# Per-chunk schedule tables for the post-scan stage, and a half-by-half tail for the last chunk

A Trainium2 kernel in Tile, reviewed for correctness before it was run.

## The reference

~~~python
import numpy as np
import jax
import jax.numpy as jnp
def _softmax(x, axis=-1):
    return jax.nn.softmax(x, axis=axis)
def _gelu(x):
    return jax.nn.gelu(x, approximate=True)
def _silu(x):
    return jax.nn.silu(x)
def _sigmoid(x):
    return jax.nn.sigmoid(x)
def _layernorm(x, axis=-1, eps=1e-05):
    m = jnp.mean(x, axis=axis, keepdims=True)
    v = jnp.var(x, axis=axis, keepdims=True)
    return (x - m) / jnp.sqrt(v + eps)
def _scatter_add(tgt, idx, src, axis=0):
    return tgt.at[idx].add(src)
def _segment_sum(src, seg, n):
    return jax.ops.segment_sum(src, seg, n)
kernel_name = 'mk_seq_preln_d1_jaxref_r8_28c167'
def setup_inputs(seed: int=0):
    np.random.seed(seed)
    _w = jnp.asarray
    def _L0_attn_setup():
        import jax, jax.numpy as jnp
        import numpy as np
        D_MODEL = 256
        D_INNER = 256
        D_XB = 64
        D_STATE = 32
        DT_RANK = 128
        D_FF = 704
        BATCH = 2
        SEQ = 128
        EPS = 1e-05
        def _rmsnorm(x, w):
            var = jnp.mean(jnp.square(x), axis=-1, keepdims=True)
            return x * jax.lax.rsqrt(var + EPS) * w
        def _selective_scan(x, dt, A, B, C):
            b, l, g, p = x.shape
            n = A.shape[-1]
            def step(h, inp):
                x_t, dt_t, B_t, C_t = inp
                dA = jnp.exp(dt_t[..., None] * A)
                h = dA * h + (dt_t * x_t)[..., None] * B_t[:, :, None, :]
                y = jnp.einsum('bgpn,bgn->bgp', h, C_t)
                return (h, y)
            h0 = jnp.zeros((b, g, p, n), x.dtype)
            xs = tuple((jnp.moveaxis(a, 1, 0) for a in (x, dt, B, C)))
            _, ys = jax.lax.scan(step, h0, xs)
            return jnp.moveaxis(ys, 0, 1)
        def _mamba(u, in_proj_w, dt_proj_w, dt_proj_b, A_log, D_param, out_proj_w):
            b, l, _ = u.shape
            zxbcdt = u @ in_proj_w.T
            splits = np.cumsum([D_INNER, D_XB, D_XB, D_INNER]).tolist()
            z, x, Bc, Cc, dt_raw = jnp.split(zxbcdt, splits, axis=-1)
            dt = jax.nn.softplus(dt_raw @ dt_proj_w.T + dt_proj_b)
            g = D_INNER // D_STATE
            g_kv = D_XB // D_STATE
            rep = g // g_kv
            x = jnp.repeat(x.reshape(b, l, g_kv, D_STATE), rep, axis=2)
            Bm = jnp.repeat(Bc.reshape(b, l, g_kv, D_STATE), rep, axis=2)
            Cm = Cc.reshape(b, l, g, D_STATE)
            A = -jnp.exp(A_log).reshape(g, D_STATE, D_STATE)
            dt = dt.reshape(b, l, g, D_STATE)
            y = _selective_scan(x, dt, A, Bm, Cm).reshape(b, l, D_INNER)
            y = y + x.reshape(b, l, D_INNER) * D_param
            y = y * jax.nn.silu(z)
            return y @ out_proj_w.T
        def _forward(hidden_states, in_proj_w, dt_proj_w, dt_proj_b, A_log, D_param, out_proj_w, gate_w, up_w, down_w, norm1_w, norm2_w):
            h = hidden_states + _mamba(_rmsnorm(hidden_states, norm1_w), in_proj_w, dt_proj_w, dt_proj_b, A_log, D_param, out_proj_w)
            xn = _rmsnorm(h, norm2_w)
            mlp = jax.nn.silu(xn @ gate_w.T) * (xn @ up_w.T) @ down_w.T
            return h + mlp
        key = jax.random.key(seed)
        ks = jax.random.split(key, 8)
        s = lambda k, shape, scale=0.02: jax.random.normal(k, shape, jnp.float32) * scale
        proj_dim = 2 * D_INNER + 2 * D_XB + DT_RANK
        return {'hidden_states': jax.random.normal(ks[0], (BATCH, SEQ, D_MODEL), jnp.float32), 'in_proj_w': s(ks[1], (proj_dim, D_MODEL)), 'dt_proj_w': s(ks[2], (D_INNER, DT_RANK)), 'dt_proj_b': jnp.full((D_INNER,), -4.6, jnp.float32), 'A_log': jnp.log(jnp.tile(jnp.arange(1, D_STATE + 1, dtype=jnp.float32), (D_INNER, 1))), 'D_param': jnp.ones((D_INNER,), jnp.float32), 'out_proj_w': s(ks[3], (D_MODEL, D_INNER)), 'gate_w': s(ks[4], (D_FF, D_MODEL)), 'up_w': s(ks[5], (D_FF, D_MODEL)), 'down_w': s(ks[6], (D_MODEL, D_FF)), 'norm1_w': jnp.ones((D_MODEL,), jnp.float32), 'norm2_w': jnp.ones((D_MODEL,), jnp.float32)}
    _L0_attn_in = _L0_attn_setup()
    def _L0_ffn_setup():
        import jax, jax.numpy as jnp
        import numpy as np
        B, S, D, H = (4, 256, 256, 1024)
        def fwht(x):
            orig_shape = x.shape
            n = orig_shape[-1]
            x = x.reshape(-1, n)
            h = 1
            while h < n:
                xb = x.reshape(-1, n // (2 * h), 2, h)
                a = xb[:, :, 0, :]
                b = xb[:, :, 1, :]
                x = jnp.stack([a + b, a - b], axis=2).reshape(-1, n)
                h *= 2
            scale = jnp.asarray(1.0 / np.sqrt(n), dtype=x.dtype)
            return (x * scale).reshape(orig_shape)
        key = jax.random.key(seed)
        kx, k1, k2, k3 = jax.random.split(key, 4)
        x = jax.random.normal(kx, (B, S, D), dtype=jnp.float32)
        W1 = jax.random.normal(k1, (H, D), dtype=jnp.float32) * (1.0 / np.sqrt(D))
        W2 = jax.random.normal(k2, (D, H), dtype=jnp.float32) * (1.0 / np.sqrt(H))
        W3 = jax.random.normal(k3, (H, D), dtype=jnp.float32) * (1.0 / np.sqrt(D))
        return {'x': x, 'W1': W1, 'W2': W2, 'W3': W3}
    _L0_ffn_in = _L0_ffn_setup()
    _d = {'L0_attn_hidden_states': _L0_attn_in['hidden_states'], 'L0_attn_in_proj_w': _L0_attn_in['in_proj_w'], 'L0_attn_dt_proj_w': _L0_attn_in['dt_proj_w'], 'L0_attn_dt_proj_b': _L0_attn_in['dt_proj_b'], 'L0_attn_A_log': _L0_attn_in['A_log'], 'L0_attn_D_param': _L0_attn_in['D_param'], 'L0_attn_out_proj_w': _L0_attn_in['out_proj_w'], 'L0_attn_gate_w': _L0_attn_in['gate_w'], 'L0_attn_up_w': _L0_attn_in['up_w'], 'L0_attn_down_w': _L0_attn_in['down_w'], 'L0_attn_norm1_w': _L0_attn_in['norm1_w'], 'L0_attn_norm2_w': _L0_attn_in['norm2_w'], 'L0_ffn_W1': _L0_ffn_in['W1'], 'L0_ffn_W2': _L0_ffn_in['W2'], 'L0_ffn_W3': _L0_ffn_in['W3']}
    _x0 = _d['L0_attn_hidden_states']
    _d['L0_attn_hidden_states'] = jax.random.normal(jax.random.fold_in(jax.random.key(seed), 1), (4, 1024, 256), dtype=_x0.dtype)
    del _x0
    return _d
def reference(L0_attn_hidden_states, L0_attn_in_proj_w, L0_attn_dt_proj_w, L0_attn_dt_proj_b, L0_attn_A_log, L0_attn_D_param, L0_attn_out_proj_w, L0_attn_gate_w, L0_attn_up_w, L0_attn_down_w, L0_attn_norm1_w, L0_attn_norm2_w, L0_ffn_W1, L0_ffn_W2, L0_ffn_W3):
    def _L0_attn_ref(hidden_states, in_proj_w, dt_proj_w, dt_proj_b, A_log, D_param, out_proj_w, gate_w, up_w, down_w, norm1_w, norm2_w):
        import jax, jax.numpy as jnp
        import numpy as np
        D_MODEL = 256
        D_INNER = 256
        D_XB = 64
        D_STATE = 32
        DT_RANK = 128
        D_FF = 704
        BATCH = 2
        SEQ = 128
        EPS = 1e-05
        def _rmsnorm(x, w):
            var = jnp.mean(jnp.square(x), axis=-1, keepdims=True)
            return x * jax.lax.rsqrt(var + EPS) * w
        def _selective_scan(x, dt, A, B, C):
            b, l, g, p = x.shape
            n = A.shape[-1]
            def step(h, inp):
                x_t, dt_t, B_t, C_t = inp
                dA = jnp.exp(dt_t[..., None] * A)
                h = dA * h + (dt_t * x_t)[..., None] * B_t[:, :, None, :]
                y = jnp.einsum('bgpn,bgn->bgp', h, C_t)
                return (h, y)
            h0 = jnp.zeros((b, g, p, n), x.dtype)
            xs = tuple((jnp.moveaxis(a, 1, 0) for a in (x, dt, B, C)))
            _, ys = jax.lax.scan(step, h0, xs)
            return jnp.moveaxis(ys, 0, 1)
        def _mamba(u, in_proj_w, dt_proj_w, dt_proj_b, A_log, D_param, out_proj_w):
            b, l, _ = u.shape
            zxbcdt = u @ in_proj_w.T
            splits = np.cumsum([D_INNER, D_XB, D_XB, D_INNER]).tolist()
            z, x, Bc, Cc, dt_raw = jnp.split(zxbcdt, splits, axis=-1)
            dt = jax.nn.softplus(dt_raw @ dt_proj_w.T + dt_proj_b)
            g = D_INNER // D_STATE
            g_kv = D_XB // D_STATE
            rep = g // g_kv
            x = jnp.repeat(x.reshape(b, l, g_kv, D_STATE), rep, axis=2)
            Bm = jnp.repeat(Bc.reshape(b, l, g_kv, D_STATE), rep, axis=2)
            Cm = Cc.reshape(b, l, g, D_STATE)
            A = -jnp.exp(A_log).reshape(g, D_STATE, D_STATE)
            dt = dt.reshape(b, l, g, D_STATE)
            y = _selective_scan(x, dt, A, Bm, Cm).reshape(b, l, D_INNER)
            y = y + x.reshape(b, l, D_INNER) * D_param
            y = y * jax.nn.silu(z)
            return y @ out_proj_w.T
        def _forward(hidden_states, in_proj_w, dt_proj_w, dt_proj_b, A_log, D_param, out_proj_w, gate_w, up_w, down_w, norm1_w, norm2_w):
            h = hidden_states + _mamba(_rmsnorm(hidden_states, norm1_w), in_proj_w, dt_proj_w, dt_proj_b, A_log, D_param, out_proj_w)
            xn = _rmsnorm(h, norm2_w)
            mlp = jax.nn.silu(xn @ gate_w.T) * (xn @ up_w.T) @ down_w.T
            return h + mlp
        return _forward(hidden_states, in_proj_w, dt_proj_w, dt_proj_b, A_log, D_param, out_proj_w, gate_w, up_w, down_w, norm1_w, norm2_w)
    def _L0_ffn_ref(x, W1, W2, W3):
        import jax, jax.numpy as jnp
        import numpy as np
        B, S, D, H = (4, 256, 256, 1024)
        def fwht(x):
            orig_shape = x.shape
            n = orig_shape[-1]
            x = x.reshape(-1, n)
            h = 1
            while h < n:
                xb = x.reshape(-1, n // (2 * h), 2, h)
                a = xb[:, :, 0, :]
                b = xb[:, :, 1, :]
                x = jnp.stack([a + b, a - b], axis=2).reshape(-1, n)
                h *= 2
            scale = jnp.asarray(1.0 / np.sqrt(n), dtype=x.dtype)
            return (x * scale).reshape(orig_shape)
        up_gate = jnp.einsum('bsd,hd->bsh', x, W1)
        up_lin = jnp.einsum('bsd,hd->bsh', x, W3)
        hidden = jax.nn.silu(up_gate) * up_lin
        hidden = fwht(hidden)
        out = jnp.einsum('bsh,dh->bsd', hidden, W2)
        return out
    x = L0_attn_hidden_states
    x = x + _L0_attn_ref(_layernorm(x, axis=-1), L0_attn_in_proj_w, L0_attn_dt_proj_w, L0_attn_dt_proj_b, L0_attn_A_log, L0_attn_D_param, L0_attn_out_proj_w, L0_attn_gate_w, L0_attn_up_w, L0_attn_down_w, L0_attn_norm1_w, L0_attn_norm2_w)
    x = x + _L0_ffn_ref(_layernorm(x, axis=-1), L0_ffn_W1, L0_ffn_W2, L0_ffn_W3)
    return x
_drawn_inputs = setup_inputs
def setup_inputs(seed=0):
    import zlib
    import numpy as np
    out = dict(_drawn_inputs(seed))
    spreads = {'L0_attn_dt_proj_b': (-4.599999904632568, 0.6),
     'L0_attn_D_param': (1.0, 0.6),
     'L0_attn_norm1_w': (1.0, 0.6),
     'L0_attn_norm2_w': (1.0, 0.6)}
    factors = {'L0_attn_in_proj_w': 5.19,
     'L0_attn_dt_proj_w': 8.0,
     'L0_attn_A_log': 8.0,
     'L0_attn_out_proj_w': 4.884,
     'L0_attn_gate_w': 21.813,
     'L0_attn_up_w': 19.537,
     'L0_attn_down_w': 19.649,
     'L0_ffn_W1': 8.0,
     'L0_ffn_W2': 8.0,
     'L0_ffn_W3': 8.0}
    for name, (base, spread) in spreads.items():
        noise = np.random.default_rng([zlib.crc32(name.encode()), seed]).standard_normal(out[name].shape)
        drawn = base * np.exp(spread * noise) if base else spread * noise
        out[name] = jnp.asarray(drawn.astype(out[name].dtype))
    for name, factor in factors.items():
        out[name] = (out[name] * factor).astype(out[name].dtype)
    return out
~~~

## The kernel before

This version passed the check below.

~~~python
from collections import defaultdict
from contextlib import ExitStack
from functools import partial
import concourse.bass as bass
import concourse.tile as tile
from concourse import mybir
from concourse._compat import with_exitstack
F32 = mybir.dt.float32
AF = mybir.ActivationFunctionType
ALU = mybir.AluOpType
PSUM = bass.MemoryType.PSUM
DRAM = bass.MemoryType.DRAM
P = 128
BATCH, SEQ, DM = 4, 1024, 256
DFF = 704
HID = 1024
T = 512
TT = T // P
EPS = 1e-5
CZ, CXB, CC, CDT = 0, 256, 384, 640
@with_exitstack
def tile_block(ctx: ExitStack, tc: tile.TileContext, a, out):
    nc = tc.nc
    wp = ctx.enter_context(tc.tile_pool(name="w", bufs=1))
    p1 = ctx.enter_context(tc.tile_pool(name="p1", bufs=1))
    p2 = ctx.enter_context(tc.tile_pool(name="p2", bufs=2))
    p3 = ctx.enter_context(tc.tile_pool(name="p3", bufs=3))
    pda = ctx.enter_context(tc.tile_pool(name="pda", bufs=4))
    sm = ctx.enter_context(tc.tile_pool(name="sm", bufs=4))
    dr = ctx.enter_context(tc.tile_pool(name="dr", bufs=2, space=DRAM))
    ps_b = ctx.enter_context(tc.tile_pool(name="ps_b", bufs=1, space=PSUM))
    ps_x = ctx.enter_context(tc.tile_pool(name="ps_x", bufs=1, space=PSUM))
    ps_y = ctx.enter_context(tc.tile_pool(name="ps_y", bufs=1, space=PSUM))
    ps_m = ctx.enter_context(tc.tile_pool(name="ps_m", bufs=4, space=PSUM))
    ctx.enter_context(tc.manual_schedule())
    def dense_psum():
        return ps_m.tile([P, T], F32, tag="dense", name="dense")
    def load(name, shape, src, dtype=F32):
        t = wp.tile(shape, dtype, tag=name, name=name)
        nc.sync.dma_start(out=t, in_=src)
        return t
    def load_x(u):
        u["x"] = p3.tile([P, TT, DM], F32, tag="x", name="x")
        b, c = u["b"], u["c"]
        nc.sync.dma_start(
            out=u["x"], in_=a["x"][b, c * T : (c + 1) * T, :].rearrange("(t p) d -> p t d", p=P)
        )
    us = [{"b": b, "c": c} for b in range(BATCH) for c in range(SEQ // T)]
    load_x(us[0])
    ident = load("ident", [P, P], a["ident"])
    n1 = load("n1", [P, 2], a["n1"])
    win = load("win", [P, 2, 768], a["win"].rearrange("(k p) f -> p k f", p=P))
    dtw = load("dtw", [P, DM], a["dtw"])
    dtb = load("dtb", [P, 2], a["dtb"])
    nega = load("nega", [P, 64], a["alog"])
    n2 = load("n2", [P, 2], a["n2"])
    dpar = load("dpar", [P, 2], a["dpar"])
    rsel = load("rsel", [P, 8, 32], a["rsel"])
    mhalf = wp.tile([P, TT], F32, tag="mhalf", name="mhalf")
    nc.vector.memset(mhalf, -0.5)
    w2h = wp.tile([P, 8, DM], F32, tag="w2h", name="w2h")
    W = {}
    def load_weights():
        W["wo"] = load("wo", [P, 2, DM], a["wo"].rearrange("(k p) f -> p k f", p=P))
        W["wg"] = load("wg", [P, 2, DFF], a["wg"].rearrange("(k p) f -> p k f", p=P))
        W["wu"] = load("wu", [P, 2, DFF], a["wu"].rearrange("(k p) f -> p k f", p=P))
        wd = W["wd"] = wp.tile([P, 6, DM], F32, tag="wd", name="wd")
        nc.sync.dma_start(
            out=wd[:, 0:5, :], in_=a["wd"][0:640, :].rearrange("(k p) f -> p k f", p=P)
        )
        nc.sync.dma_start(out=wd[0:64, 5, :], in_=a["wd"][640:DFF, :])
        W["had"] = load("had", [P, P], a["had"])
        big = W["big"] = p1.tile([P, 8, T], F32, tag="big", name="w2big")
        nc.sync.dma_start(out=big[:, :, 0:DM], in_=a["w2"].rearrange("(k p) f -> p k f", p=P))
    def load_weights2():
        W["w1"] = load("w1", [P, 2, HID], a["w1"].rearrange("(k p) f -> p k f", p=P))
        W["w3"] = load("w3", [P, 2, HID], a["w3"].rearrange("(k p) f -> p k f", p=P))
    load_x(us[1])
    def scale_win():
        for k in range(2):
            nc.vector.tensor_scalar(win[:, k, :], win[:, k, :], n1[:, k : k + 1], None, ALU.mult)
    def scale_weights():
        wo, wg, wu = (W[n] for n in ("wo", "wg", "wu"))
        nc.vector.tensor_scalar(wo, wo, 0.5, None, ALU.mult)
        for k in range(2):
            nc.vector.tensor_scalar(wg[:, k, :], wg[:, k, :], n2[:, k : k + 1], None, ALU.mult)
            nc.vector.tensor_scalar(wu[:, k, :], wu[:, k, :], n2[:, k : k + 1], None, ALU.mult)
    def hadamard(step):
        big = W["big"]
        src, dst = big[:, :, 0:DM], big[:, :, DM:T]
        if step % 2:
            src, dst = dst, src
        h = 1 << step
        for lo in range(8):
            if lo & h:
                continue
            nc.gpsimd.tensor_tensor(dst[:, lo, :], src[:, lo, :], src[:, lo + h, :], ALU.add)
            nc.gpsimd.tensor_tensor(dst[:, lo + h, :], src[:, lo, :], src[:, lo + h, :], ALU.subtract)
    def hadamard_end(k):
        pw = dense_psum().rearrange("p (k d) -> p k d", k=2)
        for j in range(2):
            nc.tensor.matmul(
                pw[:, j, :], lhsT=W["had"], rhs=W["big"][:, k + j, DM:T], start=True, stop=True
            )
        nc.scalar.mul(w2h[:, k : k + 2, :], pw, 1.0 / 32.0)
    def row_stats(u, src, ts, centred=True):
        if 0 in ts:
            u["mv"] = sm.tile([P, 2, TT], F32, tag="mv", name="mv")
        for t in ts:
            junk = p1.tile([P, DM], F32, tag="junk", name="junk")
            nm, ms = u["mv"][:, 0, t : t + 1], u["mv"][:, 1, t : t + 1]
            if centred:
                nc.scalar.activation(
                    junk, src[:, t, :], AF.Identity, scale=-1.0 / (16 * DM), accum_out=nm
                )
            nc.scalar.activation(
                junk,
                src[:, t, :],
                AF.Square,
                bias=nm if centred else 0.0,
                scale=1.0 / 16,
                accum_out=ms,
            )
    def rsqrt_eps(dst, var):
        nc.gpsimd.tensor_scalar(dst, var, EPS, 1.0, ALU.add, ALU.mult)
        nc.gpsimd.tensor_tensor(dst, dst, mhalf, ALU.pow)
    def scaled_rows(dst, src, scale, bias, ts):
        for t in ts:
            nc.scalar.activation(
                dst[:, t, :],
                src[:, t, :],
                AF.Identity,
                bias=bias[:, t : t + 1] if bias is not None else 0.0,
                scale=scale[:, t : t + 1],
            )
    def transposes(u, src):
        u["pt"] = [dense_psum() for _ in range(2)]
        for k in range(2):
            for t in range(TT):
                nc.tensor.transpose(
                    u["pt"][k][:, t * P : (t + 1) * P], src[:, t, k * P : (k + 1) * P], ident
                )
    def transposed(u, name):
        u[name] = p3.tile([P, 2, T], F32, tag="T", name=name)
        for k in range(2):
            nc.scalar.copy(u[name][:, k, :], u["pt"][k])
    def project(w, col, n, src):
        dst = dense_psum()
        for k in range(2):
            nc.tensor.matmul(
                dst[:n],
                lhsT=w[:, k, col : col + n],
                rhs=src[:, k, :],
                start=(k == 0),
                stop=(k == 1),
            )
        return dst
    todo = defaultdict(lambda: defaultdict(list))
    def at(tick, lane, fn, *args):
        todo[tick][lane].append(partial(fn, *args))
    def run(tick, lane):
        for fn in todo[tick].pop(lane, ()):
            fn()
    def gated(tick, u, dst, wa, wb, chunks, src):
        g = [{} for _ in chunks]
        def pe(i, name, w):
            c, n = chunks[i]
            g[i][name] = project(W[w], c * P, n, u[src])
        def silus():
            for i, (_, n) in enumerate(chunks):
                g[i]["si"] = p3.tile([P, T], F32, tag="si", name="si")
                nc.scalar.activation(g[i]["si"][:n], g[i]["pg"][:n], AF.Silu)
        def up(i):
            n = chunks[i][1]
            g[i]["up"] = p3.tile([P, T], F32, tag="up", name="up")
            nc.scalar.copy(g[i]["up"][:n], g[i]["pu"][:n])
        def product(i):
            c, n = chunks[i]
            nc.gpsimd.tensor_tensor(u[dst][:n, c, :], g[i]["si"][:n], g[i]["up"][:n], ALU.mult)
        three = len(chunks) == 3
        steps = [(i, *s) for s in (("pg", wa), ("pu", wb)) for i in range(len(chunks))]
        for k, step in enumerate(steps):
            at(tick + k // 2, "PE", pe, *step)
        at(tick + 1, "ACTend" if three else "ACT", silus)
        at(tick + 2, "ACT", up, 0)
        for i in range(1, len(chunks)):
            at(tick + 2, "ACTend", up, i)
        at(tick + 2, "POOL", product, 0)
        for i in range(1, len(chunks)):
            at(tick + 3, "POOL", product, i)
    def add_rows(tick, u, lhs, rhs, per_tick, lane="PE"):
        po = {}
        def pe(t):
            if t % 2 == 0:
                po[t // 2] = dense_psum().rearrange("p (t d) -> p t d", t=2)
            left, right = lhs(), rhs()
            n = len(left)
            for k in range(n):
                nc.tensor.matmul(
                    po[t // 2][:, t % 2, :],
                    lhsT=left[k][:, t * P : (t + 1) * P],
                    rhs=right[k],
                    start=(k == 0),
                    stop=(k == n - 1),
                )
        def add(i):
            hr = u["hr"][:, 2 * i : 2 * i + 2, :]
            nc.vector.tensor_tensor(hr, hr, po[i], ALU.add)
        for t in range(TT):
            at(tick + t // per_tick, lane, pe, t)
            if t % 2:
                at(tick + t // per_tick + 1, "DVE", add, t // 2)
    def pre(u, H):
        s = {}
        def small():
            s["small"] = t = sm.tile([P, 4, TT], F32, tag="s", name="s")
            rr, nmr = t[:, 0, :], t[:, 1, :]
            nc.gpsimd.tensor_scalar(rr, u["mv"][:, 1, :], 1.0 + EPS, EPS * EPS, ALU.mult, ALU.add)
            nc.gpsimd.tensor_tensor(rr, rr, mhalf, ALU.pow)
            nc.gpsimd.tensor_tensor(nmr, u["mv"][:, 0, :], rr, ALU.mult)
            nc.gpsimd.tensor_scalar(nmr, nmr, 16.0, None, ALU.mult)
            s["rr"], s["nmr"] = rr, nmr
        def small_end():
            r1, nm1 = (s["small"][:, i, :] for i in (2, 3))
            rsqrt_eps(r1, u["mv"][:, 1, :])
            nc.gpsimd.tensor_tensor(nm1, u["mv"][:, 0, :], r1, ALU.mult)
            nc.gpsimd.tensor_scalar(nm1, nm1, 16.0, None, ALU.mult)
            u["r1"], u["nm1"] = r1, nm1
        def un(ts):
            if 0 in ts:
                s["un"] = p1.tile([P, TT, DM], F32, tag="tok", name="un")
            scaled_rows(s["un"], u["x"], s["rr"], s["nmr"], ts)
        def pe_x():
            s["px"] = project(win, CXB, P, u["ut"])
            s["pr"] = project(win, CDT, P, u["ut"])
        def act_x():
            s["xb"] = p2.tile([P, T], F32, tag="tmp", name="xb")
            nc.scalar.copy(s["xb"], s["px"])
            s["raw"] = p2.tile([P, T], F32, tag="tmp", name="raw")
            nc.scalar.copy(s["raw"], s["pr"])
        def dma_xb():
            u["xbd"] = dr.tile([P, T], F32, tag="xbd", name="xbd")
            nc.sync.dma_start(out=u["xbd"], in_=s["xb"])
        def dma_xr(kv):
            if kv == 0:
                u["xr"] = p2.tile([P, 2, T], F32, tag="xr", name="xr")
            for b in range(4):
                rows = u["xbd"][32 * kv + 8 * b : 32 * kv + 8 * b + 8, :]
                nc.sync.dma_start(
                    out=u["xr"][32 * b : 32 * b + 32, kv, :],
                    in_=rows.unsqueeze(0).broadcast_to([4, 8, T]),
                )
        def pe_dt():
            s["pv"] = [dense_psum() for _ in range(2)]
            for h in range(2):
                nc.tensor.matmul(
                    s["pv"][h], lhsT=dtw[:, h * P : (h + 1) * P], rhs=s["raw"], start=True, stop=True
                )
        def act_dt(h):
            if h == 0:
                for n in ("dt", "du"):
                    s[n] = [p2.tile([P, T], F32, tag=n, name=n) for _ in range(2)]
                u["dtd"] = dr.tile([2, 32, 4, T], F32, tag="dtd", name="dtd")
                u["ud"] = dr.tile([2, 32, 4, T], F32, tag="ud", name="ud")
            nc.scalar.activation(s["dt"][h], s["pv"][h], AF.Softplus, bias=dtb[:, h : h + 1])
        def dma_dt(h):
            nc.sync.dma_start(out=u["dtd"][h].rearrange("m b t -> b m t"), in_=s["dt"][h])
        def make_u(h, eng):
            eng.tensor_tensor(s["du"][h], s["dt"][h], u["xr"][:, h, :], ALU.mult)
        def dma_u(h):
            nc.sync.dma_start(out=u["ud"][h].rearrange("m b t -> b m t"), in_=s["du"][h])
        def pe_c(h):
            s["pc"] = project(win, CC + h * P, P, u["ut"])
        def act_c(h):
            if h == 0:
                u["cd"] = dr.tile([2, P, T], F32, tag="cd", name="cd")
            s["cc", h] = p2.tile([P, T], F32, tag="tmp", name="cc")
            nc.scalar.copy(s["cc", h], s["pc"])
        def dma_c(h):
            nc.sync.dma_start(out=u["cd"][h], in_=s["cc", h])
        def pe_z(h):
            s["pz"] = project(win, CZ + h * P, P, u["ut"])
        def act_z(h):
            if h == 0:
                u["zs"] = p2.tile([P, 2, T], F32, tag="zs", name="zs")
            nc.scalar.activation(u["zs"][:, h, :], s["pz"], AF.Tanh, scale=0.5)
        def dve_z(h):
            zs = u["zs"][:, h, :]
            nc.vector.scalar_tensor_tensor(zs, zs, 1.0, s["pz"], ALU.add, ALU.mult)
        if H == 0:
            at(-45, "ACT", row_stats, u, u["x"], range(TT))
            at(-39, "POOL", small)
            at(-37, "POOL", small_end)
            at(-32, "ACT", un, range(TT))
            at(-30, "PE", lambda: transposes(u, s["un"]))
            at(-30, "ACTend", transposed, u, "ut")
            at(-24, "PE", pe_x)
            at(-23, "ACT", act_x)
            at(-23, "SP", dma_xb)
            at(-22, "SP", dma_xr, 0)
            at(-16, "PE", pe_dt)
            at(-16, "PE", pe_c, 0)
            at(-15, "PE", pe_z, 0)
            at(-15, "ACT", act_dt, 0)
            at(-13, "DVE", make_u, 0, nc.vector)
            at(-13, "SP", dma_dt, 0)
            at(-13, "SP", dma_u, 0)
            at(-12, "ACT", act_c, 0)
            at(-12, "ACT", act_dt, 1)
            at(-12, "ACT", act_z, 0)
            at(-11, "DVE", dve_z, 0)
            at(-3, "SP", dma_c, 0)
            at(0, "SP", dma_xr, 1)
        else:
            if H > 32:
                at(H - 54, "SP", load_x, u)
            at(H - 45, "ACTend", lambda: row_stats(u, u["x"], (0, 1)))
            at(H - 43, "ACTend", lambda: row_stats(u, u["x"], (2, 3)))
            at(H - 39, "POOL", small)
            at(H - 37, "POOL", small_end)
            at(H - 32, "ACT", un, (0, 1))
            at(H - 31, "ACT", un, (2, 3))
            at(H - 30, "PE", lambda: transposes(u, s["un"]))
            at(H - 30, "ACTend", transposed, u, "ut")
            at(H - 24, "PE", pe_x)
            at(H - 23, "ACT", act_x)
            at(H - 22, "SP", dma_xb)
            at(H - 19, "SPend", dma_xr, 0)
            at(H - 17, "SPend", dma_xr, 1)
            at(H - 16, "PE", pe_dt)
            at(H - 16, "PE", pe_c, 0)
            at(H - 15, "PE", pe_z, 0)
            at(H - 15, "ACT", act_dt, 0)
            at(H - 15, "ACT", act_dt, 1)
            at(H - 14, "ACT", act_c, 0)
            at(H - 14, "ACT", act_z, 0)
            at(H - 13, "DVE", dve_z, 0)
            at(H - 13, "POOL", make_u, 0, nc.gpsimd)
            at(H - 13, "SPend", dma_dt, 0)
            at(H - 11, "SPend", dma_c, 0)
            at(H - 11, "SPend", dma_u, 0)
        at(H - 10, "PE", pe_c, 1)
        at(H - 9, "ACT", act_c, 1)
        at(H - 9, "PE", pe_z, 1)
        at(H - 8, "ACT", act_z, 1)
        at(H - 8, "DVE", dve_z, 1)
        at(H - 1, "SPend", dma_c, 1)
        at(H + 5, "SPend", dma_dt, 1)
        at(H + 5, "POOL", make_u, 1, nc.gpsimd)
        at(H + 7, "SPend", dma_u, 1)
    def post(u, E):
        s = {}
        def hr(ts):
            if 0 in ts:
                u["hr"] = p2.tile([P, TT, DM], F32, tag="hr", name="hr")
            scaled_rows(u["hr"], u["x"], u["r1"], u["nm1"], ts)
        def small2():
            t = sm.tile([P, 2, TT], F32, tag="s2", name="s2")
            r3 = t[:, 1, :]
            rsqrt_eps(r3, u["mv"][:, 1, :])
            s["r3"] = r3
        def small3():
            t = sm.tile([P, 2, TT], F32, tag="s2", name="s2")
            nm, r4 = t[:, 0, :], t[:, 1, :]
            nm16, var = u["mv"][:, 0, :], u["mv"][:, 1, :]
            rsqrt_eps(r4, var)
            nc.gpsimd.tensor_tensor(nm, nm16, r4, ALU.mult)
            nc.gpsimd.tensor_scalar(nm, nm, 16.0, None, ALU.mult)
            s["r4"], s["nm"] = r4, nm
        def hn(scale, bias):
            s["tok"] = p1.tile([P, TT, DM], F32, tag="tok", name="hn")
            scaled_rows(s["tok"], u["hr"], s[scale], s[bias] if bias else None, range(TT))
        def big(name):
            u[name] = p1.tile([P, 8, T], F32, tag="big", name=name)
        def store():
            b, c = u["b"], u["c"]
            nc.sync.dma_start(
                out=out[b, c * T : (c + 1) * T, :].rearrange("(t p) d -> p t d", p=P), in_=u["hr"]
            )
        at(E + 3, "ACT", hr, (0, 1))
        at(E + 4, "ACT", hr, (2, 3))
        add_rows(
            E + 3,
            u,
            lambda: [u["yt"][:, k, :] for k in range(2)],
            lambda: [W["wo"][:, k, :] for k in range(2)],
            4,
            "PEend",
        )
        at(E + 5, "ACTend", lambda: row_stats(u, u["hr"], (0, 1), False))
        at(E + 6, "ACTend", lambda: row_stats(u, u["hr"], (2, 3), False))
        at(E + 7, "POOL", small2)
        at(E + 8, "ACT", hn, "r3", None)
        at(E + 9, "PE", lambda: transposes(u, s["tok"]))
        at(E + 9, "ACTend", transposed, u, "ht")
        at(E + 9, "POOL", lambda: nc.gpsimd.tensor_tensor(u["hr"], u["hr"], u["x"], ALU.add))
        at(E + 10, "PE", big, "m")
        sizes = [min(P, DFF - c * P) for c in range(6)]
        chunks = list(enumerate(sizes))
        for i in range(2):
            gated(E + 10 + 3 * i, u, "m", "wg", "wu", chunks[3 * i : 3 * i + 3], "ht")
        add_rows(
            E + 18,
            u,
            lambda: [u["m"][:n, c, :] for c, n in enumerate(sizes)],
            lambda: [W["wd"][:n, c, :] for c, n in enumerate(sizes)],
            1,
        )
        at(E + 20, "ACTend", lambda: row_stats(u, u["hr"], (0, 1)))
        at(E + 22, "ACTend", lambda: row_stats(u, u["hr"], (2, 3)))
        at(E + 23, "POOL", small3)
        at(E + 24, "ACT", hn, "r4", "nm")
        at(E + 25, "PE", lambda: transposes(u, s["tok"]))
        at(E + 25, "ACTend", transposed, u, "xt")
        at(E + 26, "PE", big, "g")
        chunks8 = [(c, P) for c in range(8)]
        for i in range(3):
            gated(E + 26 + 3 * i, u, "g", "w1", "w3", chunks8[3 * i : 3 * i + 3], "xt")
        add_rows(
            E + 36,
            u,
            lambda: [u["g"][:, c, :] for c in range(8)],
            lambda: [w2h[:, c, :] for c in range(8)],
            1,
        )
        at(E + 43, "SPend", store)
    an = nega.rearrange("p (h j b a) -> p h j b a", h=2, j=4, b=4)
    NQ = 16 * len(us)
    qs = [
        {"u": us[q // 16], "h": q // 8 % 2, "j": q // 2 % 4, "g": q % 2, "n": q % 16}
        for q in range(NQ)
    ]
    def spread(s, dst, src):
        m = 8 * s["j"] + 4 * s["g"]
        rows = s["u"][src][s["h"], m : m + 4].rearrange("q b t -> q (b t)")
        nc.sync.dma_start(
            out=dst.rearrange("p b t -> p (b t)"),
            in_=rows.unsqueeze(0).broadcast_to([32, 4, 4 * T]),
        )
    def dma_da(q):
        s = qs[q]
        s["da"] = pda.tile([P, 4, T], F32, tag="da", name="da")
        spread(s, s["da"], "dtd")
    def dma_ub(q):
        s = qs[q]
        s["ub"] = p2.tile([P, 4, T], F32, tag="ub", name="ub")
        spread(s, s["ub"], "ud")
    def dma_br(q):
        u, h = qs[q]["u"], qs[q]["h"]
        u["br", h] = p2.tile([P, T], F32, tag="br", name="br")
        nc.sync.dma_start(
            out=u["br", h],
            in_=u["xbd"][64 + 32 * h : 96 + 32 * h, :].unsqueeze(1).broadcast_to([32, 4, T]),
        )
    def dma_cr(q):
        s = qs[q]
        if s["g"]:
            s["cr"] = qs[q - 1]["cr"]
            return
        s["cr"] = p2.tile([P, T], F32, tag="cr", name="cr")
        src = s["u"]["cd"][s["h"], 32 * s["j"] : 32 * s["j"] + 32, :]
        nc.sync.dma_start(out=s["cr"], in_=src.unsqueeze(1).broadcast_to([32, 4, T]))
    def exp(q, b):
        s = qs[q]
        da = s["da"][:, b, :]
        nc.scalar.activation(
            da, da, AF.Exp, scale=an[:, s["h"], s["j"], b, s["g"] : s["g"] + 1]
        )
    def carry_of(s):
        return s["u"]["carry"][:, s["h"], s["j"], :, s["g"]]
    def times_b(q, b0):
        s = qs[q]
        u = s["u"]
        first = s["n"] % 8 == 0 and b0 == 0
        if first:
            u["pb"] = ps_b.tile([P, T], F32, tag="b", name="pb")
            nc.scalar.copy(u["pb"], u["br", s["h"]])
        s["bx"] = ps_x.tile([P, 2, T], F32, tag="bx", name="bx")
        by = u["br", s["h"]] if first else u["pb"]
        nc.vector.tensor_tensor(
            s["bx"], s["ub"][:, b0 : b0 + 2, :], by.unsqueeze(1).broadcast_to([P, 2, T]), ALU.mult
        )
    def scan(q, b):
        s = qs[q]
        u = s["u"]
        da = s["da"][:, b, :]
        start = 0.0 if u["c"] == 0 else carry_of(s)[:, b : b + 1]
        nc.vector.tensor_tensor_scan(da, da, s["bx"][:, b % 2, :], start, ALU.mult, ALU.add)
    def times_c(q):
        s = qs[q]
        u = s["u"]
        if u["c"] == 0:
            if s["n"] == 0:
                kept = p2.tile([P, 2, 4, 4, 2], F32, tag="carry", name="carry")
                u["carry"] = us[us.index(u) + 1]["carry"] = kept
            nc.gpsimd.tensor_copy(carry_of(s), s["da"][:, :, T - 1])
        nc.gpsimd.tensor_tensor(
            s["da"], s["da"], s["cr"].unsqueeze(1).broadcast_to([P, 4, T]), ALU.mult
        )
    def sum_states(q):
        s = qs[q]
        u = s["u"]
        first, last = s["n"] % 8 == 0, s["n"] % 8 == 7
        if first:
            u["py"] = ps_y.tile([P, T], F32, tag="y", name="py")
        for b in range(4):
            nc.tensor.matmul(
                u["py"][32 * b : 32 * b + 32, :],
                lhsT=rsel[:, 2 * s["j"] + s["g"], :],
                rhs=s["da"][:, b, :],
                start=first,
                stop=last,
            )
        if last:
            at(2 * q + 4, "DVE", y_dx, u, s["h"])
            at(2 * q + 5, "POOL0", y_z, u, s["h"])
    def y_dx(u, h):
        if h == 0:
            u["yt"] = p3.tile([P, 2, T], F32, tag="T", name="yt")
        nc.vector.scalar_tensor_tensor(
            u["yt"][:, h, :], u["xr"][:, h, :], dpar[:, h : h + 1], u["py"], ALU.mult, ALU.add
        )
    def y_z(u, h):
        nc.gpsimd.tensor_tensor(u["yt"][:, h, :], u["yt"][:, h, :], u["zs"][:, h, :], ALU.mult)
    for k, u in enumerate(us):
        pre(u, 32 * k)
        post(u, 32 * k + 32)
    def weights_ready():
        nc.scalar.activation(nega, nega, AF.Exp)
        nc.vector.tensor_scalar(nega, nega, -1.0, None, ALU.mult)
    at(-31, "ACT", weights_ready)
    at(-34, "DVE", scale_win)
    at(1, "SPend", load_weights)
    at(15, "SPend", load_weights2)
    at(16, "DVE", scale_weights)
    for i in range(3):
        at(11 + 2 * i, "POOL", hadamard, i)
    for i in range(4):
        at(18 + i, "PE", hadamard_end, 2 * i)
    for q in range(0, NQ, 8):
        at(max(2 * q - 8, -22), "SPend", dma_br, q)
    def has(q):
        return 0 <= q < NQ
    tick = min(todo)
    while todo:
        q, half = divmod(tick, 2)
        run(tick, "PE")
        run(tick, "ACT")
        if has(q + 1):
            for b in (2 * half, 2 * half + 1):
                exp(q + 1, b)
        if has(q):
            times_b(q, 2 * half)
            scan(q, 2 * half)
        run(tick, "DVE")
        if has(q):
            scan(q, 2 * half + 1)
        run(tick, "POOL0")
        if half == 0 and has(q - 1):
            times_c(q - 1)
        run(tick, "POOL")
        if half == 1 and has(q - 1):
            sum_states(q - 1)
        run(tick, "PEend")
        run(tick, "ACTend")
        run(tick, "SP")
        if half == 1:
            if has(q + 2):
                dma_ub(q + 2)
            if has(q + 3):
                dma_da(q + 3)
            if has(q + 2):
                dma_cr(q + 2)
        run(tick, "SPend")
        assert not todo[tick], (tick, list(todo[tick]))
        del todo[tick]
        tick += 1
def _laid_out(i):
    import numpy as np
    b, j, r = np.meshgrid(np.arange(4), np.arange(4), np.arange(8), indexing="ij")
    half = (32 * j + 8 * b + r).reshape(-1)
    order = np.concatenate([half, P + half])
    def cols(v):
        return v.reshape(2, P).T
    rsel = np.zeros((32, 4, 8, 32), np.float32)
    for m in range(8):
        for q in range(4):
            rsel[:, q, m, 4 * m + q] = 1.0
    had = np.ones((1, 1), np.float32)
    while had.shape[0] < P:
        had = np.block([[had, had], [had, -had]])
    w = {k.split("_", 2)[2]: v for k, v in i.items()}
    win = w["in_proj_w"].T
    laid = {
        "x": w["hidden_states"],
        "win": np.concatenate([win[:, order], win[:, 256:]], axis=1),
        "dtw": w["dt_proj_w"].T[:, order],
        "dtb": cols(w["dt_proj_b"][order]),
        "alog": w["A_log"].reshape(64, 4, 32).transpose(2, 1, 0).reshape(P, 64),
        "dpar": cols(w["D_param"][order]),
        "wo": w["out_proj_w"].T[order],
        "wg": w["gate_w"].T,
        "wu": w["up_w"].T,
        "wd": w["down_w"].T,
        "n1": cols(w["norm1_w"]),
        "n2": cols(w["norm2_w"]),
        "w1": w["W1"].T,
        "w2": w["W2"].T,
        "w3": w["W3"].T,
        "ident": np.eye(P, dtype=np.float32),
        "rsel": rsel.reshape(P, 8, 32),
        "had": had.astype(np.float32),
    }
    return {k: np.ascontiguousarray(v) for k, v in laid.items()}
def kernel(**inputs):
    import concourse.bacc as bacc
    import numpy as np
    from concourse.bass_utils import run_bass_kernel_spmd
    laid = _laid_out({k: np.asarray(v) for k, v in inputs.items()})
    nc = bacc.Bacc("TRN2", target_bir_lowering=False, num_devices=1)
    aps = {
        k: nc.dram_tensor(f"in_{k}", v.shape, mybir.dt.from_np(v.dtype), kind="ExternalInput").ap()
        for k, v in laid.items()
    }
    out = nc.dram_tensor("out_0", (BATCH, SEQ, DM), F32, kind="ExternalOutput").ap()
    with tile.TileContext(nc) as tc:
        tile_block(tc, aps, out)
    r = run_bass_kernel_spmd(nc, [{f"in_{k}": v for k, v in laid.items()}], core_ids=[0])
    return r.results[0]["out_0"]
~~~

## The change

The change shortens the end of the kernel, where no scan is left to hide the work that follows it. The offsets of `post` move into tables (`WHEN`, `WHEN_NEXT`, `WHEN_A`, `WHEN_B`), so the chunk before last runs tighter. The last chunk is split into two halves of two token tiles each, so one half's matmuls can overlap the other's activations. The halves take their row and MLP buffers from the scan tags `ub` and `da`, which are idle once the last scan step has run, because SBUF is almost full.

~~~diff
--- before.py
+++ after.py
@@ -17,8 +17,15 @@
 T = 512
 TT = T // P
 EPS = 1e-5
 CZ, CXB, CC, CDT = 0, 256, 384, 640
+def _when(hr, st1, s2, hn1, tr1, m, dn, s3, hn2, tr2, g, o2, st, per):
+    return {"hr": hr, "o1": 3, "st1": st1, "s2": s2, "hn1": hn1, "tr1": tr1, "m": m, "dn": dn,
+            "s3": s3, "hn2": hn2, "tr2": tr2, "g": g, "o2": o2, "st": st, "per": per}
+WHEN = _when(3, 5, 7, 8, 9, (10, 13), 18, 23, 24, 25, (26, 29, 32), 36, 43, 1)
+WHEN_NEXT = _when(3, 5, 7, 7, 8, (9, 12), 16, 21, 21, 22, (23, 26, 29), 32, 38, 2)
+WHEN_A = _when(2, 5, 6, 7, 8, (9, 12), 21, 23, 24, 25, (26, 29, 32), 37, 44, 2)
+WHEN_B = _when(3, 6, 7, 8, 14, (15, 18), 22, 25, 26, 34, (35, 38, 41), 45, 48, 2)
 @with_exitstack
 def tile_block(ctx: ExitStack, tc: tile.TileContext, a, out):
     nc = tc.nc
     wp = ctx.enter_context(tc.tile_pool(name="w", bufs=1))
@@ -122,9 +129,9 @@
                 accum_out=ms,
             )
     def rsqrt_eps(dst, var):
         nc.gpsimd.tensor_scalar(dst, var, EPS, 1.0, ALU.add, ALU.mult)
-        nc.gpsimd.tensor_tensor(dst, dst, mhalf, ALU.pow)
+        nc.gpsimd.tensor_tensor(dst, dst, mhalf[:, : dst.shape[1]], ALU.pow)
     def scaled_rows(dst, src, scale, bias, ts):
         for t in ts:
             nc.scalar.activation(
                 dst[:, t, :],
@@ -132,26 +139,26 @@
                 AF.Identity,
                 bias=bias[:, t : t + 1] if bias is not None else 0.0,
                 scale=scale[:, t : t + 1],
             )
-    def transposes(u, src):
+    def transposes(u, src, n=TT):
         u["pt"] = [dense_psum() for _ in range(2)]
         for k in range(2):
-            for t in range(TT):
+            for t in range(n):
                 nc.tensor.transpose(
                     u["pt"][k][:, t * P : (t + 1) * P], src[:, t, k * P : (k + 1) * P], ident
                 )
-    def transposed(u, name):
+    def transposed(u, name, n=TT):
         u[name] = p3.tile([P, 2, T], F32, tag="T", name=name)
         for k in range(2):
-            nc.scalar.copy(u[name][:, k, :], u["pt"][k])
-    def project(w, col, n, src):
+            nc.scalar.copy(u[name][:, k, 0 : n * P], u["pt"][k][:, 0 : n * P])
+    def project(w, col, n, src, N=T):
         dst = dense_psum()
         for k in range(2):
             nc.tensor.matmul(
-                dst[:n],
+                dst[:n, :N],
                 lhsT=w[:, k, col : col + n],
-                rhs=src[:, k, :],
+                rhs=src[:, k, :N],
                 start=(k == 0),
                 stop=(k == 1),
             )
         return dst
@@ -160,24 +167,26 @@
         todo[tick][lane].append(partial(fn, *args))
     def run(tick, lane):
         for fn in todo[tick].pop(lane, ()):
             fn()
-    def gated(tick, u, dst, wa, wb, chunks, src):
+    def gated(tick, u, dst, wa, wb, chunks, src, N):
         g = [{} for _ in chunks]
         def pe(i, name, w):
             c, n = chunks[i]
-            g[i][name] = project(W[w], c * P, n, u[src])
+            g[i][name] = project(W[w], c * P, n, u[src], N=N)
         def silus():
             for i, (_, n) in enumerate(chunks):
                 g[i]["si"] = p3.tile([P, T], F32, tag="si", name="si")
-                nc.scalar.activation(g[i]["si"][:n], g[i]["pg"][:n], AF.Silu)
+                nc.scalar.activation(g[i]["si"][:n, :N], g[i]["pg"][:n, :N], AF.Silu)
         def up(i):
             n = chunks[i][1]
             g[i]["up"] = p3.tile([P, T], F32, tag="up", name="up")
-            nc.scalar.copy(g[i]["up"][:n], g[i]["pu"][:n])
+            nc.scalar.copy(g[i]["up"][:n, :N], g[i]["pu"][:n, :N])
         def product(i):
             c, n = chunks[i]
-            nc.gpsimd.tensor_tensor(u[dst][:n, c, :], g[i]["si"][:n], g[i]["up"][:n], ALU.mult)
+            nc.gpsimd.tensor_tensor(
+                u[dst][:n, c, :], g[i]["si"][:n, :N], g[i]["up"][:n, :N], ALU.mult
+            )
         three = len(chunks) == 3
         steps = [(i, *s) for s in (("pg", wa), ("pu", wb)) for i in range(len(chunks))]
         for k, step in enumerate(steps):
             at(tick + k // 2, "PE", pe, *step)
@@ -187,27 +196,27 @@
             at(tick + 2, "ACTend", up, i)
         at(tick + 2, "POOL", product, 0)
         for i in range(1, len(chunks)):
             at(tick + 3, "POOL", product, i)
-    def add_rows(tick, u, lhs, rhs, per_tick, lane="PE"):
+    def add_rows(tick, u, lhs, rhs, per_tick, lane="PE", n=TT):
         po = {}
         def pe(t):
             if t % 2 == 0:
                 po[t // 2] = dense_psum().rearrange("p (t d) -> p t d", t=2)
             left, right = lhs(), rhs()
-            n = len(left)
-            for k in range(n):
+            last = len(left) - 1
+            for k in range(last + 1):
                 nc.tensor.matmul(
                     po[t // 2][:, t % 2, :],
                     lhsT=left[k][:, t * P : (t + 1) * P],
                     rhs=right[k],
                     start=(k == 0),
-                    stop=(k == n - 1),
+                    stop=(k == last),
                 )
         def add(i):
             hr = u["hr"][:, 2 * i : 2 * i + 2, :]
             nc.vector.tensor_tensor(hr, hr, po[i], ALU.add)
-        for t in range(TT):
+        for t in range(n):
             at(tick + t // per_tick, lane, pe, t)
             if t % 2:
                 at(tick + t // per_tick + 1, "DVE", add, t // 2)
     def pre(u, H):
@@ -347,84 +356,109 @@
         at(H - 1, "SPend", dma_c, 1)
         at(H + 5, "SPend", dma_dt, 1)
         at(H + 5, "POOL", make_u, 1, nc.gpsimd)
         at(H + 7, "SPend", dma_u, 1)
-    def post(u, E):
+    def post(u, E, when, t0=0, n=TT, own=False):
         s = {}
+        v = {}
+        N = n * P
+        pairs = [(t, t + 1) for t in range(0, n, 2)]
+        def rows(name):
+            return u[name][:, t0 : t0 + n]
+        def wide(name):
+            return p2.tile([P, 4, T], F32, tag="ub", name=name)[:, 0:2, :].rearrange(
+                "p b (s d) -> p (b s) d", s=2
+            )[:, 0:n, :]
         def hr(ts):
             if 0 in ts:
-                u["hr"] = p2.tile([P, TT, DM], F32, tag="hr", name="hr")
-            scaled_rows(u["hr"], u["x"], u["r1"], u["nm1"], ts)
+                v["hr"] = wide("hr") if own else p2.tile([P, TT, DM], F32, tag="hr", name="hr")
+            scaled_rows(v["hr"], rows("x"), rows("r1"), rows("nm1"), ts)
         def small2():
             t = sm.tile([P, 2, TT], F32, tag="s2", name="s2")
-            r3 = t[:, 1, :]
-            rsqrt_eps(r3, u["mv"][:, 1, :])
+            r3 = t[:, 1, :n]
+            rsqrt_eps(r3, v["mv"][:, 1, :n])
             s["r3"] = r3
         def small3():
             t = sm.tile([P, 2, TT], F32, tag="s2", name="s2")
-            nm, r4 = t[:, 0, :], t[:, 1, :]
-            nm16, var = u["mv"][:, 0, :], u["mv"][:, 1, :]
+            nm, r4 = t[:, 0, :n], t[:, 1, :n]
+            nm16, var = v["mv"][:, 0, :n], v["mv"][:, 1, :n]
             rsqrt_eps(r4, var)
             nc.gpsimd.tensor_tensor(nm, nm16, r4, ALU.mult)
             nc.gpsimd.tensor_scalar(nm, nm, 16.0, None, ALU.mult)
             s["r4"], s["nm"] = r4, nm
         def hn(scale, bias):
-            s["tok"] = p1.tile([P, TT, DM], F32, tag="tok", name="hn")
-            scaled_rows(s["tok"], u["hr"], s[scale], s[bias] if bias else None, range(TT))
+            if own:
+                if bias is None:
+                    s["tok"] = wide("hn")
+            else:
+                s["tok"] = p1.tile([P, TT, DM], F32, tag="tok", name="hn")
+            scaled_rows(s["tok"], v["hr"], s[scale], s[bias] if bias else None, range(n))
         def big(name):
-            u[name] = p1.tile([P, 8, T], F32, tag="big", name=name)
+            if own:
+                t = pda.tile([P, 4, T], F32, tag="da", name=name)
+                v[name] = t.rearrange("p b (s t) -> p (b s) t", s=2)
+            else:
+                v[name] = p1.tile([P, 8, T], F32, tag="big", name=name)
+        def plus_x():
+            nc.gpsimd.tensor_tensor(v["hr"], v["hr"], rows("x"), ALU.add)
         def store():
-            b, c = u["b"], u["c"]
+            b, lo = u["b"], u["c"] * T + t0 * P
             nc.sync.dma_start(
-                out=out[b, c * T : (c + 1) * T, :].rearrange("(t p) d -> p t d", p=P), in_=u["hr"]
+                out=out[b, lo : lo + N, :].rearrange("(t p) d -> p t d", p=P), in_=v["hr"]
             )
-        at(E + 3, "ACT", hr, (0, 1))
-        at(E + 4, "ACT", hr, (2, 3))
+        for i, ts in enumerate(pairs):
+            at(E + when["hr"] + i, "ACT", hr, ts)
         add_rows(
-            E + 3,
-            u,
-            lambda: [u["yt"][:, k, :] for k in range(2)],
+            E + when["o1"],
+            v,
+            lambda: [u["yt"][:, k, t0 * P : t0 * P + N] for k in range(2)],
             lambda: [W["wo"][:, k, :] for k in range(2)],
             4,
             "PEend",
-        )
-        at(E + 5, "ACTend", lambda: row_stats(u, u["hr"], (0, 1), False))
-        at(E + 6, "ACTend", lambda: row_stats(u, u["hr"], (2, 3), False))
-        at(E + 7, "POOL", small2)
-        at(E + 8, "ACT", hn, "r3", None)
-        at(E + 9, "PE", lambda: transposes(u, s["tok"]))
-        at(E + 9, "ACTend", transposed, u, "ht")
-        at(E + 9, "POOL", lambda: nc.gpsimd.tensor_tensor(u["hr"], u["hr"], u["x"], ALU.add))
-        at(E + 10, "PE", big, "m")
+            n,
+        )
+        for i, ts in enumerate(pairs):
+            at(E + when["st1"] + i, "ACTend", lambda ts=ts: row_stats(v, v["hr"], ts, False))
+        at(E + when["s2"], "POOL", small2)
+        lane = "ACTend" if when["hn1"] == when["s2"] else "ACT"
+        at(E + when["hn1"], lane, hn, "r3", None)
+        at(E + when["tr1"], "PE", lambda: transposes(v, s["tok"], n))
+        at(E + when["tr1"], "ACTend", transposed, v, "ht", n)
+        at(E + when["tr1"], "POOL", plus_x)
+        at(E + when["m"][0], "PE", big, "m")
         sizes = [min(P, DFF - c * P) for c in range(6)]
         chunks = list(enumerate(sizes))
-        for i in range(2):
-            gated(E + 10 + 3 * i, u, "m", "wg", "wu", chunks[3 * i : 3 * i + 3], "ht")
+        for i, t in enumerate(when["m"]):
+            gated(E + t, v, "m", "wg", "wu", chunks[3 * i : 3 * i + 3], "ht", N)
         add_rows(
-            E + 18,
-            u,
-            lambda: [u["m"][:n, c, :] for c, n in enumerate(sizes)],
+            E + when["dn"],
+            v,
+            lambda: [v["m"][:n, c, :] for c, n in enumerate(sizes)],
             lambda: [W["wd"][:n, c, :] for c, n in enumerate(sizes)],
-            1,
-        )
-        at(E + 20, "ACTend", lambda: row_stats(u, u["hr"], (0, 1)))
-        at(E + 22, "ACTend", lambda: row_stats(u, u["hr"], (2, 3)))
-        at(E + 23, "POOL", small3)
-        at(E + 24, "ACT", hn, "r4", "nm")
-        at(E + 25, "PE", lambda: transposes(u, s["tok"]))
-        at(E + 25, "ACTend", transposed, u, "xt")
-        at(E + 26, "PE", big, "g")
+            when["per"],
+            n=n,
+        )
+        for i, ts in enumerate(pairs):
+            t = E + when["dn"] + 2 * (i + 1) // when["per"]
+            at(t, "ACTend", lambda ts=ts: row_stats(v, v["hr"], ts))
+        at(E + when["s3"], "POOL", small3)
+        lane = "ACTend" if when["hn2"] == when["s3"] else "ACT"
+        at(E + when["hn2"], lane, hn, "r4", "nm")
+        at(E + when["tr2"], "PE", lambda: transposes(v, s["tok"], n))
+        at(E + when["tr2"], "ACTend", transposed, v, "xt", n)
+        at(E + when["g"][0], "PE", big, "g")
         chunks8 = [(c, P) for c in range(8)]
-        for i in range(3):
-            gated(E + 26 + 3 * i, u, "g", "w1", "w3", chunks8[3 * i : 3 * i + 3], "xt")
+        for i, t in enumerate(when["g"]):
+            gated(E + t, v, "g", "w1", "w3", chunks8[3 * i : 3 * i + 3], "xt", N)
         add_rows(
-            E + 36,
-            u,
-            lambda: [u["g"][:, c, :] for c in range(8)],
+            E + when["o2"],
+            v,
+            lambda: [v["g"][:, c, :] for c in range(8)],
             lambda: [w2h[:, c, :] for c in range(8)],
-            1,
-        )
-        at(E + 43, "SPend", store)
+            when["per"],
+            n=n,
+        )
+        at(E + when["st"], "SPend", store)
     an = nega.rearrange("p (h j b a) -> p h j b a", h=2, j=4, b=4)
     NQ = 16 * len(us)
     qs = [
         {"u": us[q // 16], "h": q // 8 % 2, "j": q // 2 % 4, "g": q % 2, "n": q % 16}
@@ -523,9 +557,16 @@
     def y_z(u, h):
         nc.gpsimd.tensor_tensor(u["yt"][:, h, :], u["yt"][:, h, :], u["zs"][:, h, :], ALU.mult)
     for k, u in enumerate(us):
         pre(u, 32 * k)
-        post(u, 32 * k + 32)
+        E = 32 * k + 32
+        if k < len(us) - 2:
+            post(u, E, WHEN)
+        elif k == len(us) - 2:
+            post(u, E, WHEN_NEXT)
+        else:
+            post(u, E, WHEN_A, 0, 2, True)
+            post(u, E, WHEN_B, 2, 2, True)
     def weights_ready():
         nc.scalar.activation(nega, nega, AF.Exp)
         nc.vector.tensor_scalar(nega, nega, -1.0, None, ALU.mult)
     at(-31, "ACT", weights_ready)
~~~

## The check

The check is the build for the chip, then a run in the instruction-level simulator with its race detector on. The run must end, and the outputs must be finite and agree with the reference within bounds. The ways it can end:

A. it passes
B. a data race: two accesses to the same memory (SBUF, PSUM or DRAM) that nothing orders, a PSUM bank conflict among them
C. a semaphore race: a wait that different increments can meet, or an increment or clear that is not ordered with a wait and can change what the wait sees
D. deadlock or hang: instructions wait on each other for ever, whether the build finds the cycle, the simulator stops, or the run times out
E. NaN or inf turns up in an output or on the way
F. wrong values: finite, but they differ from the reference by more than the check allows
G. a read of memory that was never written or still holds another tile's data, or an access out of bounds
H. the build refuses the kernel: no space, an operand or instruction that the hardware rules do not allow, or a check of the builder such as low-precision accumulation
I. the chip stops the program with an error

## The review, before the run

**Slots of tag `ub` (least trusted).** `wide` allocates `p2.tile([P, 4, T], F32, tag="ub", name=name)`, and `p2` has `bufs=2`. The last chunk has E = 256. The scan's own `ub` tiles are finished with by `times_b(127)` at tick 255, so both slots are free after that.

The first writes, all on ACT and in this order, are:
- `hr` of half A at 258.
- `hr` of half B at 259.
- `hn` of half A at 263.
- `hn` of half B at 264.

That is four tiles for two slots. The last accessor of each `hr` is `store`, at 300 for A and 304 for B. A slot returns only after all of its tile's accessors.

So `hn` of A waits for a store. A's store needs the final `add`, which needs `g`, then `xt`, `ht` and the transposes of `hn` A itself. B's store is queued behind the same ACT stream. The cycle is closed whatever order the queues run in. Reusing `s["tok"]` for the second `hn` saves a fifth and sixth tile, but not the third and fourth. The builder should report a slot deadlock.

**`WHEN_NEXT`, `g` against `o2`.** The third gate starts at E+29 with two chunks. `at(tick + 3, "POOL", product, i)` puts the product of chunk 7 at E+32. `o2` is also 32, on lane `PE`, which the loop runs before `POOL`.

The first two row groups therefore read `v["g"][:, 7, :]` before it is written in program order, so no RAW edge exists. Those bytes of the single `big` slot last held chunk 7 of chunk 5's `g`, since `m` writes only chunks 0 to 5. The simulator would refuse that read, but only if the build succeeded. The other pairs leave a gap:
- `WHEN_NEXT` m: last product 15, `dn` 16.
- A: 15 to 21, and 35 to 37.
- B: 21 to 22, and 44 to 45.

**Dense PSUM, four slots.** At E+14, PE emits A's `pu1` and `pu2`, then B's two transposes, while `pu0` is still unread. That is five tiles. `up(0)` on ACT in the same tick frees one and does not depend on the transposes, so this is a stall rather than a real cycle. At E+34 and E+37 the count is exactly four.

**Tag `da`, four slots.** Exactly four tiles are needed: `m` and `g` for each half. The scan's last reader, `sum_states(127)`, is at 257, and the first `m` write is at 267. Safe.

**Tag `T`, three slots.** `yt` of the last chunk is last read at 259. `ht` of A comes at 264, B's at 270, and the `xt` tiles at 281 and 290. Each is read out within a few ticks. Safe.

**`tok`, `big`, `hr` for chunk 6.** `hn` at 231 follows the transposes at 217. `m` is first written at 235, after the last read of the earlier `g` at 231. Safe.

**Same-tick order.** With `hn1 == s2` or `hn2 == s3` the lane becomes `ACTend`, which runs after `POOL`. Statistics on `ACTend` follow the DVE `add` of the same tick, and `2 * (i + 1) // per` matches it. `y_z` on `POOL0` at 259 precedes both `o1` on `PEend`. Safe.

**Shapes.** `wide` merges `b` and `s` contiguously to 256-wide rows. `da` viewed as `[P, 8, 256]` matches N = 256. `mhalf[:, : dst.shape[1]]` fits both widths. `row_stats` fills only the columns that `[:, 1, :n]` reads. The store offset `c*T + t0*P` is right. SBUF gains no new tag.

**Semaphores and numerics.** Tile generates all semaphores. The arithmetic per row is unchanged.

The `ub` shortage is a build-time failure, so it comes before the stale read.

A 3%, B 1%, C 1%, D 69%, E 1%, F 3%, G 19%, H 2%, I 1%.

Forecast: D

## The result

The version deadlocked.

~~~text
DeadlockException: Deadlock detected!
Tile hn_6186 (needed by I-6187, InstActivation from kernel.py::136) is waiting for a slot of tag 'ub' of pool 'p2' (bufs=2); all of that tag's slots are held by hr_6151, hr_6156.
If the tiles on a line above must be live at the same time, raise bufs= for their tag or give some of them another tag.
  line 667, in kernel: with tile.TileContext(nc) as tc:
~~~

## The repair

A later version passed the same check. Against the failing version:

~~~diff
--- before.py
+++ after.py
@@ -22,7 +22,7 @@
     return {"hr": hr, "o1": 3, "st1": st1, "s2": s2, "hn1": hn1, "tr1": tr1, "m": m, "dn": dn,
             "s3": s3, "hn2": hn2, "tr2": tr2, "g": g, "o2": o2, "st": st, "per": per}
 WHEN = _when(3, 5, 7, 8, 9, (10, 13), 18, 23, 24, 25, (26, 29, 32), 36, 43, 1)
-WHEN_NEXT = _when(3, 5, 7, 7, 8, (9, 12), 16, 21, 21, 22, (23, 26, 29), 32, 38, 2)
+WHEN_NEXT = _when(3, 5, 7, 7, 8, (9, 12), 16, 21, 21, 22, (23, 26, 29), 33, 38, 2)
 WHEN_A = _when(2, 5, 6, 7, 8, (9, 12), 21, 23, 24, 25, (26, 29, 32), 37, 44, 2)
 WHEN_B = _when(3, 6, 7, 8, 14, (15, 18), 22, 25, 26, 34, (35, 38, 41), 45, 48, 2)
 @with_exitstack
@@ -370,7 +370,9 @@
             )[:, 0:n, :]
         def hr(ts):
             if 0 in ts:
-                v["hr"] = wide("hr") if own else p2.tile([P, TT, DM], F32, tag="hr", name="hr")
+                if t0 == 0:
+                    u["hr"] = p2.tile([P, TT, DM], F32, tag="hr", name="hr")
+                v["hr"] = rows("hr")
             scaled_rows(v["hr"], rows("x"), rows("r1"), rows("nm1"), ts)
         def small2():
             t = sm.tile([P, 2, TT], F32, tag="s2", name="s2")
~~~

## Which parts matter

Each of these was run through the same check:

- only the part of the repair at lines 25 to 25 (from `WHEN_NEXT = _when(3, 5, 7, 7, 8, (9, 12), 16, 21, 21, 22, (23, 26, 29)`) of the failing version: deadlocked, as before
- only the part of the repair at lines 373 to 373 (from `v["hr"] = wide("hr") if own else p2.tile([P, TT, DM], F32, tag="hr", n`) of the failing version: read memory that it had not written, or went out of bounds ("RuntimeError: Attempt to read data for sbuf tensor g_5936 (id: 831) accessed memory that's potentially conflicting with /   - g_5295 (line 402, id: 747)")

## Why

**The fault.** For the last chunk, `wide` takes both `hr` and `hn` from the scan's tag: `p2.tile([P, 4, T], F32, tag="ub", name=name)`. The pool has `bufs=2`. Each half needs an `hr` and an `hn` that live at the same time, so the two halves need four tiles where two slots exist.

**Order of events.** For the last chunk (k = 7) `E = 32 * k + 32` is 256. The scan's last use of `ub` is `times_b(127)` at tick 255. The code then first writes these tiles through `scaled_rows`, on ACT:

- tick 258: `hr` of half A (`WHEN_A`, `hr` = 2), first slot
- tick 259: `hr` of half B (`WHEN_B`, `hr` = 3), second slot
- tick 263: `hn` of half A (`hn1` = 7)
- tick 264: `hn` of half B (`hn1` = 8)

The two holders, `hr_6151` and `hr_6156`, thus come before the waiter in code order. `hn_6186` is half A's: it is the first `hn` of the last chunk, and the message shows both slots still held by `hr` tiles.

An `hr` slot is returned only after its last accessor, which is `store`, at 300 for A and 304 for B. The store of A lies behind `hn` of A in data: `hn` feeds the transposes, `ht`, `m` and the `add` into the same `hr`, and later `xt`, `g` and the last `add`. The store of B lies behind `hn` of B in the same way, and that tile takes its turn for the tag after `hn` of A. Neither slot can come free, and the build reports it.

**What the repair does.** The `hr` hunk removes the deadlock. Half A allocates one full `[P, TT, DM]` tile under tag `hr`, and each half takes its rows with `v["hr"] = rows("hr")`. After the scan, tag `ub` then serves only the two `hn` tiles, one slot each. The second `hn` of each half reuses `s["tok"]`, so it asks for no more.

Tag `hr` has a slot to give. Chunk 5's tile is stored at 192 + 43 = 235, and chunk 6 holds the other until 262. This is a cure: the number of live tiles drops to the number of slots. The run with that hunk alone got past the deadlock.

**A second, separate fault.** That same run then stopped on a read of `g_5936` "potentially conflicting with" `g_5295`. The other repair line answers this one.

In `WHEN_NEXT` the third gate of `g` starts at E+29. Chunk 7's product is emitted at `tick + 3`, which is E+32, on POOL. `o2` was also 32, on lane `PE`, which the loop runs first. Token tiles 0 and 1 therefore read `v["g"][:, 7, :]` ahead of its write in program order. The single `big` slot still held the preceding chunk's `g` there, because `m` fills only chunks 0 to 5.

With `o2` = 33 the product comes first. That line alone left the deadlock as it was, and the `hr` hunk alone removed it, so the line has nothing to do with the reported failure; but with the `hr` hunk alone the version still failed.

**Not settled.** Raising `bufs` on `p2` was not run. By the count above, and with ACT in the order written, three slots would still stick, since `hn` of B would wait on a slot that `hn` of A keeps until later work on the same ACT stream. Whether four slots fit in SBUF is not shown.

## On a chip

The deadlock is found while the kernel is built, so no program reaches a chip; the code shows a real shortage of storage and not a checker's scruple, since placing `hn` in those bytes anyway would overwrite an `hr` that is still needed. The second fault would by the code give wrong values for the first two token tiles of chunk 6, because its matmuls would read the earlier chunk's product; neither was run on a chip.

## The review in hindsight

The forecast was right, and so was the cause. The deciding step was to list the first writes of tag `ub` in tick order and set them against `bufs=2`: "That is four tiles for two slots." It then followed the release of each `hr` to its `store`, and that store back to `hn`. The message names the same waiter and holders.

The review also found the second fault, `o2` = 32 against the product at E+32, and said it would show only if the build succeeded. The run with the `hr` hunk alone bore that out, down to the earlier `g` tile in the slot. No step in it is contradicted by the runs shown.

## What to carry to other kernels

When buffers are moved onto a tag that another phase has finished with, count the new tiles that live at the same time against `bufs`; that the old tiles are idle does not settle it. For each tile find its last accessor, and ask whether that accessor depends on a later tile of the same tag. When a hand-written schedule is tightened, compare the last producer's tick and lane with the first consumer's, because in an equal tick the lane order decides which is emitted first. A build failure can hide a second fault, so each part of a repair deserves its own run.
